# A change to a kernel

A Trainium2 kernel in raw Bass. Each change is traced through the code before it is run; then its result is given, and at the end why.

## The inputs

From the reference program:

~~~python
kernel_name = 'mk_macaron_d2_jaxref_r8_eb73b3'
~~~

The reference program's inputs, by name, type and shape:

~~~text
L0_attn_hidden_states: float32 [2, 512, 256]
L0_attn_Wq: float32 [256, 256]
L0_attn_bq: float32 [256]
L0_attn_Wk: float32 [128, 256]
L0_attn_bk: float32 [128]
L0_attn_Wv: float32 [128, 256]
L0_attn_bv: float32 [128]
L0_attn_Wo: float32 [256, 256]
L0_attn_bo: float32 [256]
L0_attn_rand_matrix: float32 [8, 16]
L0_ffn_wq_gate: int32 [704, 256]
L0_ffn_s_gate: float32 [704]
L0_ffn_wq_up: int32 [704, 256]
L0_ffn_s_up: float32 [704]
L0_ffn_wq_down: int32 [256, 704]
L0_ffn_s_down: float32 [256]
L1_attn_W_in: float32 [256, 8512]
L1_attn_conv_w: float32 [4352, 4]
L1_attn_conv_b: float32 [4352]
L1_attn_A: float32 [64]
L1_attn_D: float32 [64]
L1_attn_dt_bias: float32 [64]
L1_attn_norm_w: float32 [4096]
L1_attn_W_out: float32 [4096, 256]
L1_ffn_w_gate_up: float32 [2048, 256]
L1_ffn_w_proj: float32 [256, 1024]
~~~

## The kernel

This version passes the check below. Parts that the changes do not touch are left out, as marked.

~~~python
from contextlib import ExitStack
import concourse.bass as bass
import numpy as np
from concourse import mybir
fp32 = mybir.dt.float32
f32r = mybir.dt.float32r
bf16 = mybir.dt.bfloat16
i32 = mybir.dt.int32
ALU = mybir.AluOpType
ACT = mybir.ActivationFunctionType
AX = mybir.AxisListType
P = 128
BATCH, SEQ, DIM = 2, 512, 256
# ... lines 14 to 16 left out
HALF = 512
F0, F1 = 704, 1024
J0, J1 = (F0 + P - 1) // P, F1 // P
# ... lines 20 to 22 left out
NH, NKV, HD, RF = 16, 8, 16, 8
# ... lines 24 to 41 left out
class Ticks:
    def __init__(self, eng, u, offsets):
        self.v = {}
        for d in offsets:
            x = u + (d + 1 + CREDIT)
            self.v[d] = x if isinstance(x, int) else eng.snap(x)
    def at(self, d):
        return self.v[d]
class Chain:
    def __init__(self, sem):
        self.sem, self.n = sem, 0
    def step(self, ins):
        ins.then_inc(self.sem, 1)
        self.n += 1
        return self.n
    def wait(self, eng, n=None):
        eng.wait_ge(self.sem, self.n if n is None else n)
def macaron(nc, a, stages=6):
    ctx = ExitStack()
    with ctx:
# ... lines 62 to 64 left out
        def sem(name):
            if name not in sems:
                sems[name] = ctx.enter_context(nc.semaphore(name))
            return sems[name]
        X = sb("X", [P, TILES, DIM])
        W0 = sb("W0", [P, J0, WCOLS], i32)
        W0F = W0[:, :, :].bitcast(fp32)
        W1 = sb("W1", [P, J1, WCOLS], bf16)
        ring = sb("ring", [P, 2, WCOLS], f32r)
        XH = sb("XH", [P, DK, TOK], f32r)
        XL = sb("XL", [P, DK, TOK], f32r)
        HH = sb("HH", [P, 2, TOK], f32r)
        HL = sb("HL", [P, 2, TOK], f32r)
        ident = sb("ident", [P, P])
        identb = sb("identb", [P, P], bf16)
        ones = sb("ones", [P, P])
# ... lines 81 to 83 left out
        sGU = sb("sGU", [P, 2, J0])
# ... lines 85 to 121 left out
        SLICES = 2 * J0
        NS = NQ // SLICES
        SG_N = NS // GROUP
        QW = fa.take(J0, NS)
# ... lines 126 to 132 left out
        at = Arena()
# ... lines 134 to 139 left out
        ROB = at.take(2, NQK * HD)
# ... lines 141 to 160 left out
        XF = ma.take(DK, TOK)
# ... lines 162 to 183 left out
        ST = ma.take(2, 3, P)
        T1 = ma.take(2, 3 * P)
        YY = ma.take(2, SEQ)
        YG = ma.take(2, SEQ)
        YQ = ma.take(SEQ)
        YA = ma.take(2, SEQ)
# ... lines 190 to 202 left out
        pB = mp.take(TILES * SH)
        pC = mp.take(TILES * SH)
        pCST = mp.take(TOK)
        pCV = mp.take(4, SEQ)
        assert mp.at <= ma.at - (2 * DK * 2 * P + 2 * DIM + 2 * SEQ)
        block = ctx.enter_context(nc.Block())
        RING0, RING1 = [0, J0], [2 * J0, 2 * J0 + J1]
        J_OF = {0: (0, J0), 2: (J0, J0), 3: (2 * J0, J1), 5: (2 * J0 + J1, J1)}
        vs = Chain(sem("vector_step"))
        as_ = Chain(sem("scalar_step"))
        gs = Chain(sem("pool_step"))
        pe_ = Chain(sem("tensor_step"))
        bar = sem("stage_barrier")
        def barrier(eng, n):
            eng.drain().then_inc(bar, 1)
            eng.wait_ge(bar, 5 * n)
        def credit(eng, names):
            for n in names:
                eng.sem_inc(sem(n), CREDIT)
        def ln_vector(dve, call, xn):
            halves = (range(0, TILES // 2), range(TILES // 2, TILES))
            for half in halves:
# ... lines 225 to 230 left out
                dve.tensor_scalar(var[:, half[0]:half[-1] + 1], mv[:, half[0]:half[-1] + 1, 1], LN_EPS, None,
                                  ALU.add).then_inc(sem("ln_var"), 1)
            for n, half in enumerate(halves):
                dve.wait_ge(sem("ln_rstd"), 2 * call + n + 1)
                for t in half:
                    dve.tensor_scalar(xn[:, t, :], X[:, t, :], mv[:, t, 0:1], rstd[:, t:t + 1],
                                      ALU.subtract, ALU.mult).then_inc(sem("xn_ready"), 1)
# ... lines 238 to 242 left out
        def ln_tensor(pe, turn, xn):
            for t in range(TILES):
                n = t // 4
                pe.wait_ge(sem("xn_ready"), TILES * turn + t + 1)
                for k in range(DK):
                    mm = pe.transpose(ps[:, 4 + 2 * n + k, (t % 4) * P:(t % 4 + 1) * P],
                                      xn[:, t, k * P:(k + 1) * P], ident[:, :])
                if t % 4 == 3:
                    mm.then_inc(sem("xt_ready"), 1)
        def ln_split_scalar(act, turn, n):
            act.wait_ge(sem("xt_ready"), 2 * turn + n + 1)
# ... lines 254 to 256 left out
        def ln_split_vector(dve, turn, split, n):
# ... lines 258 to 279 left out
        def ffn_pool(pool, stage):
            c0, J = J_OF[stage]
            layer = 0 if J == J0 else 1
            def squares(c, tick):
                for n in range(2):
                    pool.wait_ge(sem(f"sq_ready{n}"), tick.at(-2 * J0))
                    pool.wait_ge(sem(f"sq_added{n}"), tick.at(-2 * J0 - 1))
                    pool.tensor_tensor(SQA[:, n, :], SQA[:, n, :], SQ[:, n, :],
                                       ALU.add).then_inc(sem(f"sq_added{n}"), 1)
# ... lines 289 to 294 left out
            def body(k):
                for par in range(2):
                    c = c0 + 2 * k + par
                    t = Ticks(pool, c, [0] + ([-2 * J0, -2 * J0 - 1] if layer else [-1]))
                    new = Ticks(pool, c + 2, [-2])
                    j = pool.snap(2 * k + (par + 2))
# ... lines 301 to 304 left out
                    if not layer:
                        ternary_round(pool, pool.snap(c), par, t)
            with pool.Fori(0, J // 2 - 1) as k:
                body(k)
            for par in range(2):
                c = c0 + J - 2 + par
                if layer:
                    squares(c, Ticks(pool, c, [-2 * J0, -2 * J0 - 1]))
                else:
                    ternary_round(pool, c, par, Ticks(pool, c, [-1, 0]))
        def ffn_tensor(pe, stage):
# ... lines 316 to 320 left out
            if stage == 3:
                pe.wait_ge(sem("ternary_kept"), J1)
# ... lines 323 to 361 left out
            if J == J1:
                for n in range(2):
                    pe.wait_ge(sem(f"sq_added{n}"), c0 - 2 * J0 + J + CREDIT)
                for t in range(TILES):
                    mm = pe.matmul(ps[:, 4, t:t + 1], SQA[:, t // 4, (t % 4) * P:(t % 4 + 1) * P],
                                   ones[:, 0:1], start=True, stop=True)
                mm.then_inc(sem("ssq_ready"), 1)
        def ffn_scalar(act, stage):
            c0, J = J_OF[stage]
            layer = 0 if J == J0 else 1
# ... lines 372 to 375 left out
            def tile(c, j, par):
                t = Ticks(act, c, [0, -2] + ([-2 * J0 - 1] if layer else []))
# ... lines 378 to 384 left out
                for n in range(2):
# ... lines 386 to 390 left out
                    if layer:
                        act.wait_ge(sem(f"sq_added{n}"), t.at(-2 * J0 - 1))
# ... lines 393 to 398 left out
        def ffn_vector(dve, stage):
            c0, J = J_OF[stage]
            layer = 0 if J == J0 else 1
            split = SPLITS[stage]
            ln_vector(dve, stage, XN)
            if stage == 0:
                dve.wait_ge(sem("w0_loaded"), 48)
                vs.step(dve.tensor_scalar(W0F, W0[:, :, :], -ZERO_POINT, None, ALU.add))
# ... lines 407 to 411 left out
            def tile(c, j, par):
                t = Ticks(dve, c, [0, -1] + ([-2 * J0 - 1] if layer else [-2]))
                for n in range(2):
                    dve.wait_ge(sem(f"sg_ready{n}"), t.at(0))
                    dve.wait_ge(sem(f"lo_ready{n}"), t.at(-1))
                    if layer:
                        dve.wait_ge(sem(f"sq_ready{n}"), t.at(-2 * J0 - 1))
                    dve.scalar_tensor_tensor(H32[:, n, :], ps[:, 5 + 2 * n, :],
                                             1.0 if layer else sGU[:, 1, ds(j, 1)], SG[:, n, :],
                                             ALU.mult, ALU.mult).then_inc(sem(f"h_ready{n}"), 1)
# ... lines 422 to 441 left out
            else:
                call = 0 if stage == 3 else 1
                dve.wait_ge(sem("ssq_ready"), call + 1)
                dve.tensor_scalar(ssq[:, :], ps[:, 4, 0:TILES], 1.0 / F1, F32_EPS, ALU.mult,
                                  ALU.add).then_inc(sem("ffn_ms"), 1)
# ... lines 447 to 462 left out
        def ternary_scales(dve, par, t):
# ... lines 464 to 467 left out
            dve.tensor_reduce(qgs, grp(QB[:, par, :]), AX.X, ALU.add, apply_absolute_value=True).then_inc(sem("q_sum"), 1)
            after("q_sum")
            with nc.allow_low_precision("the reference's scales are bfloat16"):
                dve.tensor_scalar(qgm, qgs, 1.0 / GROUP, None, ALU.mult).then_inc(sem("q_mean"), 1)
# ... lines 472 to 475 left out
            dve.tensor_scalar(qgt, qgs, 0.5 + 1.0 / 512, None, ALU.mult).then_inc(sem("q_limit"), 1)
        def ternary_values(dve, par, t):
# ... lines 478 to 483 left out
            dve.scalar_tensor_tensor(grp(QU), qb, -1.0, wide(qgt), ALU.mult, ALU.is_gt).then_inc(sem("q_below"), 1)
# ... lines 485 to 488 left out
            dve.tensor_tensor(qt, qt, wide(qgs), ALU.mult).then_inc(sem("q_value"), 1)
        def ternary_round(pool, slice_, par, t):
# ... lines 491 to 495 left out
            pool.tensor_tensor(out[:, ds(slice_, 1), :].squeeze(1), QB[:, par, :], QD, ALU.add).then_inc(sem("q_done"), 1)
# ... lines 497 to 527 left out
        def value_products(eng, q):
            sc = SC[:, q, :].rearrange("p (h g) -> p h g", g=NKV).unsqueeze(2).broadcast_to([P, NH, HD, NKV])
            v = AV[:, q, :].rearrange("p (g d) -> p d g", g=NKV).unsqueeze(1).broadcast_to([P, NH, HD, NKV])
            return eng.tensor_tensor(PR1[:, q, :].rearrange("p (h d g) -> p h d g", h=NH, d=HD), sc, v, ALU.mult)
        def att_vector(dve):
# ... lines 533 to 535 left out
            def did(ins, name):
                ins.then_inc(sem(name), 1)
            def rotate(t, tile0):
                need = lambda name: dve.wait_ge(sem(name), t.at(0))
                need("a_qkv")
                did(dve.tensor_tensor(AQK, ps[:, 1:3, 0:NQK * HD],
                                      BQ[:, 0:NQK * HD].unsqueeze(1).broadcast_to([P, 2, NQK * HD]), ALU.add), "a_qkb")
                need("a_qkb")
                for q in range(2):
# ... lines 545 to 548 left out
                    dve.tensor_tensor(heads(ROA[:, q, :]), qk, cs, ALU.mult)
                    dve.tensor_tensor(heads(ROB[:, q, :])[:, :, 0:h], qk[:, :, h:HD],
                                      sn[:, :, 0:h].broadcast_to([P, NQK, h]), ALU.mult)
                    ins = dve.tensor_tensor(heads(ROB[:, q, :])[:, :, h:HD], qk[:, :, 0:h],
                                            sn[:, :, h:HD].broadcast_to([P, NQK, h]), ALU.mult)
                did(ins, "a_r1")
                need("a_r1")
                did(dve.tensor_tensor(ROT, ROA, ROB, ALU.add), "a_rot")
                need("a_sq")
                did(dve.tensor_reduce(ANS, ROA.rearrange("p a (h e) -> p (a h) e", e=HD), AX.X, ALU.add), "a_ss")
                need("a_ss")
                did(dve.tensor_scalar(ANS, ANS, 1e-12, None, ALU.max), "a_ssm")
            def keep_values(t):
                need = lambda name: dve.wait_ge(sem(name), t.at(0))
                need("a_qkv")
                did(dve.tensor_tensor(AV, ps[:, 1:3, NQK * HD:QKV],
                                      BQ[:, NQK * HD:QKV].unsqueeze(1).broadcast_to([P, 2, NKV * HD]), ALU.add), "a_vb")
            def phases(t):
# ... lines 567 to 573 left out
                did(dve.tensor_tensor(phv[:, :, 0:RF], ps[:, 5, 0:2 * NQK * RF].rearrange("p (h e) -> p h e", e=RF),
                                      inv, ALU.mult), "a_ph")
                need("a_ph")
                did(dve.tensor_scalar(phv[:, :, RF:2 * RF], phv[:, :, 0:RF], float(np.pi / 2), None, ALU.add), "a_ph2")
                need("a_ph2")
                did(dve.tensor_scalar(KR, PH, 1.0 / TWO_PI, MAGIC, ALU.mult, ALU.add), "a_k1")
# ... lines 580 to 582 left out
                did(dve.scalar_tensor_tensor(PH, KR, -PI_HI, PH, ALU.mult, ALU.add), "a_m1")
                need("a_m1")
                did(dve.scalar_tensor_tensor(PH, KR, -PI_LO, PH, ALU.mult, ALU.add), "a_m2")
# ... lines 586 to 602 left out
            def sum_scores(q):
                return dve.tensor_reduce(SC[:, q, :], PR1[:, q, :].rearrange("p (s f) -> p s f", f=HD), AX.X, ALU.add)
            def sum_values(q, tile0):
                return dve.tensor_reduce(AO[:, ds(tile0 + q, 1), :].squeeze(1),
                                         PR1[:, q, :].rearrange("p (s g) -> p s g", g=NKV), AX.X, ALU.add)
# ... lines 608 to 611 left out
            with dve.Fori(0, PAIRS - 1) as k:
                t = Ticks(dve, k + 1, [-1, 0])
                rotate(t, dve.snap(2 * k + 2))
                attend(t, dve.snap(2 * k), -1)
# ... lines 616 to 618 left out
            for m in range(TILES // 2):
                dve.wait_ge(sem("y_ready"), m + 1)
                vs.step(dve.tensor_tensor(AT1[:, m % 2, :, :], ps[:, 4 + m, :].rearrange("p (a d) -> p a d", a=2),
                                          BO.unsqueeze(1).broadcast_to([P, 2, DIM]), ALU.add))
                vs.wait(dve)
                vs.step(dve.tensor_tensor(X[:, 2 * m:2 * m + 2, :], X[:, 2 * m:2 * m + 2, :], AT1[:, m % 2, :, :], ALU.add))
# ... lines 625 to 634 left out
        def att_scalar(act):
# ... lines 636 to 639 left out
            with act.Fori(0, PAIRS) as i:
# ... lines 641 to 649 left out
                act.activation(warm[:, 0:1], ones[:, 0:1], ACT.Sin)
# ... lines 651 to 656 left out
        def att_tensor(pe):
# ... lines 658 to 667 left out
            for i in range(PAIRS):
# ... lines 669 to 672 left out
                for q in range(2):
                    for r in range(3):
                        mm = pe.transpose(ps[:, 3 + q, r * P:(r + 1) * P], ROT[:, q, r * P:(r + 1) * P], ident[:, :])
# ... lines 676 to 682 left out
            for g in range(TILES // 2):
                pe.wait_ge(sem("y_loaded"), 16 * (g // 2 + 1))
                for q in range(2):
                    for k in range(DK):
                        mm = pe.transpose(ps[:, g, (2 * q + k) * P:(2 * q + k + 1) * P],
                                          YIN[:, 2 * g + q, k * P:(k + 1) * P], ident[:, :])
# ... lines 689 to 695 left out
        def att_sync(sp):
            pieces = aod.rearrange("(b h g q d) -> b g q h d", b=BATCH, h=NH, g=CHUNKS, d=HD)
            rows = aod.rearrange("(b m p f) -> b p m f", b=BATCH, p=P, f=DIM)
            with sp.Fori(0, BATCH) as b:
                for half in range(2):
                    sp.wait_ge(sem("a_ao"), Ticks(sp, 2 * b + half, [0]).at(0))
                    for q in range(2):
                        g = 2 * half + q
                        sp.dma_start(pieces[ds(b, 1), g, :, :, :].squeeze(0),
                                     AO[:, ds(sp.snap(CHUNKS * b + g), 1), :].squeeze(1)
                                     .rearrange("p (h d) -> p h d", d=HD)).then_inc(sem("ao_stored"), 16)
                sp.wait_ge(sem("ao_stored"), sp.snap(16 * CHUNKS * b + 16 * CHUNKS))
                sp.dma_start(YIN.rearrange("p (b m) f -> p b m f", b=BATCH)[:, ds(b, 1), :, :].squeeze(1),
                             rows[ds(b, 1), :, :, :].squeeze(0)).then_inc(sem("y_loaded"), 16)
        MIX_CREDITS = {
            "tensor": ["m_x", "m_z", "m_xt", "m_st", "m_pi", "m_py", "m_out"],
            "scalar": ["m_cv", "m_xs", "m_sz", "m_e", "m_ex", "m_wos", "m_wh", "m_xk"],
            "vector": ["m_diff", "m_c1", "m_c2", "m_conv", "m_mm", "m_s1", "m_s2", "m_s3",
                       "m_t1", "m_t2", "m_t3", "m_yg"],
            "pool": ["m_xw", "m_sq", "m_ya", "m_wl", "m_sub"],
            "sync": [],
        }
        UNITS = CT
        DMA_U = 16
        def mix_sync(sp):
            sp.dma_start(BCW, a["w_bc"]).then_inc(sem("mp_loaded"), 16)
            sp.dma_start(DTW, a["w_dt"]).then_inc(sem("mp_loaded"), 16)
            sp.dma_start(DTB, a["dt_bias"].unsqueeze(0).broadcast_to([P, SH])).then_inc(sem("mp_loaded"), 16)
            sp.dma_start(AB, a["A"].unsqueeze(0).broadcast_to([P, SH])).then_inc(sem("mp_loaded"), 16)
            sp.dma_start(CVP, a["conv"]).then_inc(sem("mp_loaded"), 16)
            sp.dma_start(DP, a["D"]).then_inc(sem("mp_loaded"), 16)
# ... lines 727 to 730 left out
            for b in range(BATCH):
# ... lines 732 to 741 left out
                for par in range(2):
                    free = Ticks(sp, b * UNITS + par, [-2]).at(-2)
                    load_zx(par, par, free)
                    load_csb(par, par, free)
                def pair(k, last):
                    snap = lambda x: x if isinstance(x, int) else sp.snap(x)
                    tile = [snap(2 * k + par) for par in range(2)]
                    free = [Ticks(sp, b * UNITS + 2 * k + par, [-2, 0]) for par in range(2)]
                    used = [t.at(0) for t in free]
                    free = [t.at(-2) for t in free]
                    for par in range(2):
                        if not last:
                            next_tile = sp.snap(2 * k + (2 + par))
                            load_zx(par, next_tile, used[par])
                        sp.wait_ge(sem("m_e"), free[par])
                        sp.dma_start(CSE[:, par, :], rows(tile[par]).unsqueeze(1)
                                     .broadcast_to([2, SP, SEQ])).then_inc(sem(f"cse_loaded{par}"), 16)
                        if not last:
                            load_csb(par, next_tile, used[par])
                    for par in range(2):
                        sp.wait_ge(sem("m_wos"), free[par])
                        sp.dma_start(WO[:, par, :],
                                     a["w_out"][ds(tile[par], 1), :, :].squeeze(0)).then_inc(sem(f"wo_loaded{par}"), 16)
                with sp.Fori(0, UNITS // 2 - 1) as k:
                    pair(k, False)
                pair(UNITS // 2 - 1, True)
        def mix_prep_vector(dve):
# ... lines 769 to 773 left out
            def step(ins):
                vs.step(ins)
                vs.wait(dve)
            dve.wait_ge(sem("dtp_ready"), 1)
            step(dve.tensor_tensor(th(pA), th(ps[:, 0, :]), wide(DTB), ALU.add))
            step(dve.tensor_scalar(pB, pA, 0.0, None, ALU.max))
            dve.scalar_tensor_tensor(pC, pB, -2.0, pA, ALU.mult, ALU.add).then_inc(sem("prep_vector"), 1)
            dve.wait_ge(sem("prep_scalar"), 1)
            dve.tensor_scalar(pA, pC, 1.0, None, ALU.add).then_inc(sem("prep_vector"), 1)
            dve.wait_ge(sem("prep_vector"), 2)
            step(dve.tensor_scalar(pDA, pA, -1.0, 1e-30, ALU.add, ALU.max))
            step(dve.reciprocal(pDA, pDA))
            step(dve.tensor_tensor(pDA, pDA, pC, ALU.mult))
            step(dve.scalar_tensor_tensor(pC, pA, 1.0, pC, ALU.is_equal, ALU.mult))
            dve.wait_ge(sem("prep_scalar"), 2)
            step(dve.tensor_tensor(pDA, pDA, pCS, ALU.mult))
            step(dve.tensor_tensor(pDA, pDA, pC, ALU.add))
            step(dve.tensor_tensor(flat(DT), pDA, pB, ALU.add))
            dve.tensor_tensor(th(pDA), DT, wide(AB), ALU.mult).then_inc(sem("prep_vector"), 1)
# ... lines 793 to 801 left out
            for s in (1, 2, 3):
                for i in range(4):
                    w = CVP[:, CT + i // 2, TAPS - 1 - s:TAPS - s]
                    ins = dve.scalar_tensor_tensor(pCV[:, i, s:SEQ], ps[:, 1 + i, 0:SEQ - s], w, pCV[:, i, s:SEQ],
                                                   ALU.mult, ALU.add)
                    if s < 3:
                        vs.step(ins)
                    else:
                        ins.then_inc(sem("bc_conv"), 1)
# ... lines 811 to 813 left out
            step(dve.tensor_tensor(flat(DEC), flat(DEC), flat(DT), ALU.mult))
            dve.wait_ge(sem("g_ready"), 1)
            dve.tensor_tensor(GM.rearrange("p (a c) i -> p a c i", a=2),
                              ps[:, 3:5, :].rearrange("p a (c i) -> p a c i", i=P),
                              tri[:, :].unsqueeze(1).unsqueeze(1).broadcast_to([P, 2, CHUNKS, P]),
                              ALU.mult).then_inc(sem("prep_done"), 1)
# ... lines 820 to 851 left out
        def mix_prep_tensor(pe):
# ... lines 853 to 867 left out
            pe.matmul(ps[:, 6, :], ones[:, :], pDA, start=True, stop=True)
            pe.matmul(ps[:, 5, :], tri[:, :], pDA, start=True, stop=True).then_inc(sem("cs_ready"), 1)
            pe.wait_ge(sem("cs_kept"), 1)
            for t in range(TILES):
                mm = pe.transpose(ps[0:SH, 7 * (t // 4), (t % 4) * P:(t % 4 + 1) * P],
                                  pCS[:, t * SH:(t + 1) * SH], ident[:, :])
            mm.then_inc(sem("cst_turned"), 1)
            pe.wait_ge(sem("bc_done"), 4)
            for t in range(TILES):
                mm = pe.transpose(ps[:, 1 + t // 4, (t % 4) * P:(t % 4 + 1) * P], BT[:, t * P:(t + 1) * P], ident[:, :])
            mm.then_inc(sem("btk_turned"), 1)
            for t in range(TILES):
                mm = pe.matmul(ps[:, 3 + t // 4, (t % 4) * P:(t % 4 + 1) * P], BT[:, t * P:(t + 1) * P],
                               CTm[:, t * P:(t + 1) * P], start=True, stop=True)
            mm.then_inc(sem("g_ready"), 1)
# ... lines 883 to 894 stand in the diff
                def project(par, bank, col):
                    n = 0
                    for k in range(DK):
# ... lines 898 to 909 left out
                def turn_x(par, t):
                    pe.wait_ge(sem("m_xs"), t.at(0))
                    pe.wait_ge(sem("m_xk"), t.at(-1))
                    for c in range(CHUNKS):
                        mm = pe.transpose(ps[:, BXT, c * P:(c + 1) * P], XS[:, par, c * P:(c + 1) * P], ident[:, :])
# ... lines 915 to 939 left out
                def product(par, t):
                    pe.wait_ge(sem("m_yg"), t.at(0))
                    pe.wait_ge(sem("m_wos"), t.at(0))
                    for c in range(CHUNKS):
                        mm = pe.matmul(ps[:, BO0 + c // 2, (c % 2) * DIM:(c % 2 + 1) * DIM],
                                       YG[:, par, c * P:(c + 1) * P], WOS[:, par, :],
                                       start=False, stop=True, skip_group_check=True)
                    mm.then_inc(sem("m_out"), 1)
                u0 = b * UNITS
                def pair(k, last):
                    u = u0 + 2 * k
                    t = [Ticks(pe, u + par, [-1, 0]) for par in range(2)]
                    if not last:
                        nxt = [Ticks(pe, u + 2 + par, [-1, 0]) for par in range(2)]
                    if not last:
                        project_x(0, nxt[0])
                    states(1, t[1])
                    if not last:
                        project_z(0, nxt[0])
                    inter(0, t[0])
                    intra(0, t[0])
                    if not last:
                        project_x(1, nxt[1])
                    inter(1, t[1])
                    intra(1, t[1])
                    if not last:
                        turn_x(0, nxt[0])
                    product(0, t[0])
                    if not last:
                        project_z(1, nxt[1])
# ... lines 970 to 980 stand in the diff
                def steady():
                    if b:
                        pe.wait_ge(sem("mix_out"), b)
                    for o in range(2):
                        pe.matmul(ps[:, BO0 + o, :], zerob[:, 0:P], zerob[:, :], start=True, stop=True)
                    with pe.Fori(0, UNITS // 2 - 1) as k:
                        pair(k, False)
                    pair(UNITS // 2 - 1, True)
                def finish():
                    pe.wait_ge(sem("m_ya"), (b + 1) * UNITS + CREDIT)
# ... lines 991 to 997 stand in the diff
                def keep_high(par, t, loads):
                    act.wait_ge(sem(f"zx_loaded{par}"), loads)
                    act.wait_ge(sem("m_z"), t.at(-2))
                    act.activation(WH[:, par, :, :], WZX[:, par, :, :], ACT.Copy).then_inc(sem("m_wh"), 1)
                first = 16 * (b * UNITS // 2 + 1)
                def exponentials(par, diff, used):
                    act.wait_ge(sem("m_diff"), diff)
                    act.wait_ge(sem("m_mm"), used)
                    act.activation(EX[:, par, :, :], CSB[:, par, :, :], ACT.Exp).then_inc(sem("m_ex"), 1)
                def last_tap(par, t, tile):
                    w = CVP[:, ds(tile, 1), :].squeeze(1)
                    act.wait_ge(sem("m_x"), t.at(0))
                    act.wait_ge(sem("m_xs"), t.at(-2))
                    act.nop(nofuse=True)
                    act.activation(CV[:, par, :], ps[:, BX, :], ACT.Identity, bias=w[:, TAPS:TAPS + 1],
                                   scale=w[:, TAPS - 1:TAPS]).then_inc(sem("m_cv"), 1)
                def pair(k, last):
                    snap = lambda x: x if isinstance(x, int) else act.snap(x)
                    ts = [Ticks(act, b * UNITS + 2 * k + par, [-2, 0, 2]) for par in range(2)]
                    tile = [snap(2 * k + par) for par in range(2)]
                    loads = snap(k * 16 + first)
                    def keep_next(par):
                        if not last:
                            keep_high(par, Ticks(act, b * UNITS + 2 * k + 2 + par, [-2]), act.snap(k * 16 + (first + 16)))
                    def keep_turned(par):
                        act.wait_ge(sem("m_xt"), ts[par].at(0))
                        act.wait_ge(sem("m_py"), ts[par].at(-2))
                        act.activation(XTK[:, par, :], ps[:, BXT, :], ACT.Copy).then_inc(sem("m_xk"), 1)
                    def silu_x(par):
                        act.wait_ge(sem("m_conv"), ts[par].at(0))
                        act.wait_ge(sem("m_t2"), ts[par].at(-2))
                        act.activation(XS[:, par, :], CV[:, par, :], ACT.Silu).then_inc(sem("m_xs"), 1)
                    def silu_z(par):
                        act.wait_ge(sem("m_z"), ts[par].at(0))
                        act.wait_ge(sem("m_yg"), ts[par].at(-2))
                        act.activation(SZ[:, par, :], ps[:, BZ, :], ACT.Silu).then_inc(sem("m_sz"), 1)
                    act.activation(warm[:, 0:1], ones[:, 0:1], ACT.Silu)
# ... lines 1035 to 1042 stand in the diff
                    act.activation(warm[:, 1:2], ones[:, 0:1], ACT.Exp)
                    for par in range(2):
                        t, now = ts[par], ts[par].at(0)
                        act.wait_ge(sem(f"cse_loaded{par}"), loads)
                        act.wait_ge(sem("m_t1"), t.at(-2))
                        act.activation(EE[:, par, :], CSE[:, par, :], ACT.Exp).then_inc(sem("m_e"), 1)
                        act.wait_ge(sem(f"wo_loaded{par}"), loads)
                        act.wait_ge(sem("m_out"), t.at(-2))
                        act.nop(nofuse=True)
                        act.activation(WOS[:, par, :], WO[:, par, :], ACT.Copy,
                                       scale=NP_[:, ds(tile[par], 1)] if not isinstance(tile[par], int)
                                       else NP_[:, tile[par]:tile[par] + 1]).then_inc(sem("m_wos"), 1)
                    keep_next(1)
                    if not last:
# ... lines 1057 to 1063 stand in the diff
                        act.wait_ge(sem("prep_done"), 3)
                    last_tap(0, Ticks(act, b * UNITS, [-2, 0]), 0)
                    for par in range(2):
                        t = Ticks(act, b * UNITS + par, [-2, 0])
                        exponentials(par, t.at(0), t.at(-2))
                def steady():
# ... lines 1070 to 1076 stand in the diff
            for n in range(2):
                ins = pool.tensor_tensor(XL[:, :, n * HALF:(n + 1) * HALF], XF[:, :, n * HALF:(n + 1) * HALF],
# ... lines 1079 to 1084 stand in the diff
                    pool.tensor_tensor(WL[:, par, :, :], WZX[:, par, :, :], WH[:, par, :, :].bitcast(fp32),
                                       ALU.subtract).then_inc(sem("m_wl"), 1)
                def differences(par, head, loads):
                    pool.wait_ge(sem(f"csb_loaded{par}"), loads)
                    v = CSB[:, par, :, :].rearrange("p h (c i) -> p h c i", i=P)
                    pool.tensor_tensor(v, v, CSJ[:, b * CHUNKS:(b + 1) * CHUNKS, ds(head, 2)].rearrange("p c h -> p h c")
                                       .unsqueeze(3).broadcast_to([P, 2, CHUNKS, P]), ALU.subtract).then_inc(sem("m_sub"), 1)
                first = 16 * (b * UNITS // 2 + 1)
                def weigh(par, t, head):
                    pool.wait_ge(sem("m_xk"), t.at(0))
                    pool.wait_ge(sem("m_st"), t.at(-2))
                    pool.tensor_tensor(
                        XW[:, par, :].rearrange("p (c h e) -> p c h e", c=3, h=2),
# ... lines 1098 to 1127 stand in the diff
                        pool.wait_ge(sem("dec_arg"), 1)
                    for par in range(2):
                        differences(par, 2 * par, first)
                    if b == 0:
# ... lines 1132 to 1151 stand in the diff
            def batch(b):
                def bound(par, t):
                    dve.wait_ge(sem("m_sub"), t.at(0))
                    dve.tensor_scalar(CSB[:, par, :, :], CSB[:, par, :, :], EXP_MAX, None, ALU.min).then_inc(sem("m_diff"), 1)
                def weights(par, t):
# ... lines 1157 to 1159 left out
                    dve.tensor_tensor(MM[:, par, :, :], EX[:, par, :, :], g.unsqueeze(1).broadcast_to([P, 2, SEQ]),
                                      ALU.mult).then_inc(sem("m_mm"), 1)
# ... lines 1162 to 1165 left out
                def next_state(c, par, t, head):
                    dve.wait_ge(sem((None, "m_s1", "m_s2")[c]), t.at(0))
                    for h in range(2):
                        part = slice(h * SP, (h + 1) * SP)
                        ins = dve.scalar_tensor_tensor(ST[:, par, c, part], ST[:, par, c - 1, part],
                                                       CD[:, b * CHUNKS + c, ds(head + h, 1)],
                                                       ps[:, BST, c * P + h * SP:c * P + (h + 1) * SP],
                                                       ALU.mult, ALU.add)
                    ins.then_inc(sem((None, "m_s2", "m_s3")[c]), 1)
                def skip(par, t, tile):
                    dve.wait_ge(sem("m_py"), t.at(0))
                    dve.wait_ge(sem("m_yg"), t.at(-2))
                    dve.scalar_tensor_tensor(YY[:, par, :], XS[:, par, :], DP[:, ds(tile, 1)], ps[:, BPY, :],
                                             ALU.mult, ALU.add).then_inc(sem("m_t2"), 1)
                def decay(par, t):
                    dve.wait_ge(sem("m_pi"), t.at(0))
                    dve.wait_ge(sem("m_e"), t.at(0))
                    dve.tensor_tensor(T1[:, par, :], ps[:, BPI, 0:3 * P], EE[:, par, P:SEQ], ALU.mult).then_inc(sem("m_t1"), 1)
                def both(par, t):
                    dve.wait_ge(sem("m_t2"), t.at(0))
                    dve.wait_ge(sem("m_t1"), t.at(0))
                    dve.tensor_tensor(YY[:, par, P:SEQ], YY[:, par, P:SEQ], T1[:, par, :], ALU.add).then_inc(sem("m_t3"), 1)
                def gate(par, t):
                    dve.wait_ge(sem("m_t3"), t.at(0))
                    dve.wait_ge(sem("m_sq"), t.at(-2))
                    dve.wait_ge(sem("m_out"), t.at(-2))
                    dve.tensor_tensor(YG[:, par, :], YY[:, par, :], SZ[:, par, :], ALU.mult).then_inc(sem("m_yg"), 1)
                def tap(s, par, t, tile):
                    name = (None, "m_c1", "m_c2", "m_conv")[s]
                    dve.wait_ge(sem((None, "m_cv", "m_c1", "m_c2")[s]), t.at(0))
                    dve.scalar_tensor_tensor(CV[:, par, s:SEQ], ps[:, BX, 0:SEQ - s],
                                             CVP[:, ds(tile, 1), TAPS - 1 - s:TAPS - s].squeeze(1), CV[:, par, s:SEQ],
                                             ALU.mult, ALU.add).then_inc(sem(name), 1)
                u0 = b * UNITS
                def pair(k, last):
                    snap = lambda x: x if isinstance(x, int) else dve.snap(x)
                    t0, t1 = [Ticks(dve, u0 + 2 * k + par, [-2, -1, 0]) for par in range(2)]
                    tile = [snap(2 * k + par) for par in range(2)]
                    head = [snap(4 * k + 2 * par) for par in range(2)]
                    if not last:
                        n0, n1 = [Ticks(dve, u0 + 2 * k + 2 + par, [0]) for par in range(2)]
                        next_tile = [dve.snap(2 * k + (2 + par)) for par in range(2)]
                    weights(0, t0)
                    if not last:
                        bound(0, n0)
# ... lines 1211 to 1219 stand in the diff
                    next_state(1, 1, t1, head[1])
                    if not last:
                        tap(2, 0, n0, next_tile[0])
                    next_state(2, 1, t1, head[1])
                    if not last:
                        tap(3, 0, n0, next_tile[0])
                    decay(0, t0)
# ... lines 1227 to 1235 stand in the diff
                    if not last:
# ... lines 1237 to 1243 stand in the diff
                    for par in range(2):
                        for s in (1, 2, 3):
                            tap(s, par, first[par], par)
                def steady():
                    with dve.Fori(0, UNITS // 2 - 1) as k:
                        pair(k, False)
                    pair(UNITS // 2 - 1, True)
                def finish():
                    dve.wait_ge(sem("mix_ss"), b + 1)
                    dve.tensor_scalar(ssq[:, 0:CHUNKS], ps[:, BPY, 0:CHUNKS], 1.0 / INNER, LN_EPS, ALU.mult,
                                      ALU.add).then_inc(sem("mix_ms"), 1)
                    dve.wait_ge(sem("mix_rms"), b + 1)
                    for c in range(CHUNKS):
                        t = b * CHUNKS + c
                        vs.step(dve.scalar_tensor_tensor(X[:, t, :], ps[:, BO0 + c // 2, (c % 2) * DIM:(c % 2 + 1) * DIM],
# ... lines 1259 to 1265 stand in the diff
                credit(eng, table.get(who, []))
        @block.sync
        def _(sp):
# ... lines 1269 to 1272 left out
            early = J0 * NS // C1
# ... lines 1274 to 1299 left out
            barrier(sp, 6)
            sp.dma_start(a["out"].rearrange("(t p) d -> p t d", p=P), X[:, :, :]).then_inc(sem("out_stored"), 16)
            sp.wait_ge(sem("out_stored"), 16)
        @block.gpsimd
        def _(pool):
            credits(pool, "pool")
            ins = pool.memset(ident[:, :], 0.0)
            pool.memset(ones[:, :], 1.0).then_inc(sem("consts"), 1)
            pool.memset(zerob[:, :], 0.0)
            pool.memset(mhalf[:, :], -0.5)
            pool.drain().then_inc(sem("pool_made"), 1)
            pool.wait_ge(sem("pool_made"), 1)
            pool.affine_select(out=ident[:, :], in_=ident[:, :], compare_op=ALU.not_equal, fill=1.0, base=0,
                               pattern=[[-1, P]], channel_multiplier=1)
            pool.affine_select(out=tri[:, :], in_=ones[:, :], compare_op=ALU.is_ge, fill=0.0, base=0,
# ... lines 1315 to 1317 left out
            pool.tensor_copy(identb[:, :], ident[:, :])
# ... lines 1319 to 1331 left out
            if stages > 3:
                ln_pool(pool, 3)
                pool.wait_ge(sem("ternary_kept"), J1)
# ... lines 1335 to 1412 left out
def layouts(i):
# ... lines 1414 to 1416 left out
    def tiles(gate, up, down, J, fill):
        F = gate.shape[0]
        out = np.full((P, J, WCOLS), fill, gate.dtype)
        for j in range(J):
            n = min(P, F - j * P)
            for g, w in enumerate((gate, up)):
# ... lines 1423 to 1426 left out
    z["w0"] = tiles(i["L0_ffn_wq_gate"], i["L0_ffn_wq_up"], i["L0_ffn_wq_down"], J0, int(ZERO_POINT))
    s = np.zeros((2, J0 * P), np.float32)
    s[0, :F0], s[1, :F0] = i["L0_ffn_s_gate"], i["L0_ffn_s_up"]
    z["s_gu"] = c(s.reshape(2, J0, P).transpose(2, 0, 1))
# ... lines 1431 to 1441 left out
    lay = lambda t: c(np.tile(t, (BATCH, 1)).reshape(TILES, P, HD).transpose(1, 0, 2))
# ... lines 1443 to 1459 left out
def kernel(**inputs):
# ... lines 1461 to 1469 left out
    return r.results[0]["out_x"].reshape(BATCH, SEQ, DIM)
~~~

## The check

Each version is built for the chip and then run in the instruction-level simulator with its race detector on. The run must end, and the outputs must be finite and agree with the reference within bounds. A version can fail by a data race, a semaphore race, a deadlock, NaN or inf, wrong values, a read of memory that it has not written, or a refusal by the build. The simulator fills memory that was never written with NaN and refuses most reads of bytes that still belong to an earlier tile.

## Change 1, to the kernel above

~~~diff
--- before.py
+++ after.py
@@ -883,12 +883,13 @@
         BX, BZ, BXT, BST, BPI, BPY, BO0 = 0, 1, 2, 3, 4, 5, 6
         def in_turn(batch):
             parts = [batch(b) for b in range(BATCH)]
-            for b, (prologue, steady, finish) in enumerate(parts):
-                prologue()
+            for b, (start, turn, steady, finish) in enumerate(parts):
+                start()
                 if b:
-                    parts[b - 1][2]()
+                    parts[b - 1][3]()
+                turn()
                 steady()
-            parts[-1][2]()
+            parts[-1][3]()
         def mix_tensor(pe):
             pe.wait_ge(sem("prep_done"), 3)
             def batch(b):
@@ -970,11 +971,12 @@
                         turn_x(1, nxt[1])
                         states(0, nxt[0])
                     product(1, t[1])
-                def prologue():
+                def start():
                     for par in range(2):
                         t = Ticks(pe, u0 + par, [-1, 0])
                         project_x(par, t)
                         project_z(par, t)
+                def turn():
                     turn_x(0, Ticks(pe, u0, [-1, 0]))
                     turn_x(1, Ticks(pe, u0 + 1, [-1, 0]))
                     states(0, Ticks(pe, u0, [-1, 0]))
@@ -991,7 +993,7 @@
                     for c in range(CHUNKS):
                         mm = pe.matmul(ps[:, BPY, c:c + 1], YA[:, b, c * P:(c + 1) * P], ones[:, 0:1], start=True, stop=True)
                     mm.then_inc(sem("mix_ss"), 1)
-                return prologue, steady, finish
+                return start, turn, steady, finish
             in_turn(batch)
         def mix_scalar(act):
             def batch(b):
@@ -1035,8 +1037,8 @@
                     keep_next(0)
                     silu_x(0)
                     last_tap(1, ts[1], tile[1])
+                    keep_turned(0)
                     silu_z(0)
-                    keep_turned(0)
                     silu_x(1)
                     silu_z(1)
                     keep_turned(1)
@@ -1057,7 +1059,7 @@
                         last_tap(0, Ticks(act, b * UNITS + 2 * k + 2, [-2, 0]), act.snap(2 * k + 2))
                         exponentials(0, ts[0].at(2), ts[0].at(0))
                         exponentials(1, ts[1].at(2), ts[1].at(0))
-                def prologue():
+                def start():
                     for par in range(2):
                         keep_high(par, Ticks(act, b * UNITS + par, [-2]), first)
                     if b == 0:
@@ -1070,7 +1072,7 @@
                     with act.Fori(0, UNITS // 2 - 1) as k:
                         pair(k, False)
                     pair(UNITS // 2 - 1, True)
-                return prologue, steady, lambda: None
+                return start, lambda: None, steady, lambda: None
             in_turn(batch)
         def mix_pool(pool):
             pool.wait_ge(sem("m_xh"), 2)
@@ -1079,6 +1081,15 @@
                                          XH[:, :, n * HALF:(n + 1) * HALF].bitcast(fp32), ALU.subtract)
             ins.then_inc(sem("m_xl"), 1)
             pool.wait_ge(sem("m_xl"), 1)
+            def add_squares(b, par, t):
+                pool.wait_ge(sem("m_yg"), t.at(0))
+                pool.wait_ge(sem("m_ya"), t.at(-1))
+                pool.tensor_tensor(YQ, YG[:, par, :], YG[:, par, :], ALU.mult).then_inc(sem("m_sq"), 1)
+                pool.wait_ge(sem("m_sq"), t.at(0))
+                pool.tensor_tensor(YA[:, b, :], YA[:, b, :], YQ, ALU.add).then_inc(sem("m_ya"), 1)
+            def last_squares(b):
+                for par in range(2):
+                    add_squares(b, par, Ticks(pool, (b + 1) * UNITS - 2 + par, [-1, 0]))
             def batch(b):
                 def keep_low(par, t):
                     pool.wait_ge(sem("m_wh"), t.at(0))
@@ -1098,30 +1109,21 @@
                         XTK[:, par, 0:3 * P].rearrange("p (c h e) -> p c h e", c=3, h=2),
                         DEC[:, b * CHUNKS:b * CHUNKS + 3, ds(head, 2)].unsqueeze(3).broadcast_to([P, 3, 2, SP]),
                         ALU.mult).then_inc(sem("m_xw"), 1)
-                def add_squares(par, t):
-                    pool.wait_ge(sem("m_yg"), t.at(0))
-                    pool.wait_ge(sem("m_ya"), t.at(-1))
-                    pool.tensor_tensor(YQ, YG[:, par, :], YG[:, par, :], ALU.mult).then_inc(sem("m_sq"), 1)
-                    pool.wait_ge(sem("m_sq"), t.at(0))
-                    pool.tensor_tensor(YA[:, b, :], YA[:, b, :], YQ, ALU.add).then_inc(sem("m_ya"), 1)
-                def pair(k, left):
+                def pair(k, more):
                     snap = lambda x: x if isinstance(x, int) else pool.snap(x)
                     ts = [Ticks(pool, b * UNITS + 2 * k + par, [-1, 0]) for par in range(2)]
-                    if left:
-                        nxt = [Ticks(pool, b * UNITS + 2 * k + 2 + par, [-2, 0]) for par in range(2)]
-                        head = [snap(4 * k + (4 + 2 * par)) for par in range(2)]
-                        keep_low(1, nxt[1])
-                    if left > 1:
+                    nxt = [Ticks(pool, b * UNITS + 2 * k + 2 + par, [-2, 0]) for par in range(2)]
+                    head = [snap(4 * k + (4 + 2 * par)) for par in range(2)]
+                    keep_low(1, nxt[1])
+                    if more:
                         keep_low(0, Ticks(pool, b * UNITS + 2 * k + 4, [0]))
                         for par in range(2):
                             differences(par, snap(4 * k + (8 + 2 * par)), snap(k * 16 + (first + 32)))
-                    if left:
-                        weigh(0, nxt[0], head[0])
-                    add_squares(0, ts[0])
-                    if left:
-                        weigh(1, nxt[1], head[1])
-                    add_squares(1, ts[1])
-                def prologue():
+                    weigh(0, nxt[0], head[0])
+                    add_squares(b, 0, ts[0])
+                    weigh(1, nxt[1], head[1])
+                    add_squares(b, 1, ts[1])
+                def start():
                     for par in range(2):
                         keep_low(par, Ticks(pool, b * UNITS + par, [0]))
                     if b == 0:
@@ -1132,20 +1134,24 @@
                         pool.wait_ge(sem("prep_done"), 3)
                         pool.memset(YA, 0.0).then_inc(sem("ya_zero"), 1)
                         pool.wait_ge(sem("ya_zero"), 1)
+                    else:
+                        last_squares(b - 1)
                     for par in range(2):
                         differences(par, 4 + 2 * par, first + 16)
                     keep_low(0, Ticks(pool, b * UNITS + 2, [0]))
+                def turn():
                     for par in range(2):
                         weigh(par, Ticks(pool, b * UNITS + par, [-2, 0]), 2 * par)
                 def steady():
                     with pool.Fori(0, UNITS // 2 - 2) as k:
-                        pair(k, 2)
-                    pair(UNITS // 2 - 2, 1)
+                        pair(k, True)
+                    pair(UNITS // 2 - 2, False)
                 def finish():
-                    pair(UNITS // 2 - 1, 0)
+                    if b == BATCH - 1:
+                        last_squares(b)
                     pool.wait_ge(sem("mix_ms"), b + 1)
                     pool.tensor_tensor(rstd[:, 0:CHUNKS], ssq[:, 0:CHUNKS], mhalf[:, 0:CHUNKS], ALU.pow).then_inc(sem("mix_rms"), 1)
-                return prologue, steady, finish
+                return start, turn, steady, finish
             in_turn(batch)
         def mix_vector(dve):
             dve.wait_ge(sem("prep_done"), 3)
@@ -1211,9 +1217,9 @@
                     first_state(0, t0)
                     weights(1, t1)
                     next_state(1, 0, t0, head[0])
+                    next_state(2, 0, t0, head[0])
                     if not last:
                         bound(1, n1)
-                    next_state(2, 0, t0, head[0])
                     first_state(1, t1)
                     if not last:
                         tap(1, 0, n0, next_tile[0])
@@ -1227,9 +1233,9 @@
                     skip(0, t0, tile[0])
                     both(0, t0)
                     gate(0, t0)
+                    decay(1, t1)
                     if not last:
                         tap(1, 1, n1, next_tile[1])
-                    decay(1, t1)
                     if not last:
                         tap(2, 1, n1, next_tile[1])
                     skip(1, t1, tile[1])
@@ -1237,7 +1243,7 @@
                         tap(3, 1, n1, next_tile[1])
                     both(1, t1)
                     gate(1, t1)
-                def prologue():
+                def start():
                     first = [Ticks(dve, u0 + par, [0]) for par in range(2)]
                     for par in range(2):
                         bound(par, first[par])
@@ -1259,7 +1265,7 @@
                                                          rstd[:, c:c + 1], X[:, t, :], ALU.mult, ALU.add))
                     vs.wait(dve)
                     dve.sem_inc(sem("mix_out"), 1)
-                return prologue, steady, finish
+                return start, lambda: None, steady, finish
             in_turn(batch)
         def credits(eng, who):
             for table in (FFN_CREDITS, ATT_CREDITS, MIX_CREDITS):
~~~

### Trace

1. Hunks in order.
 - `in_turn`: parts become four pieces, run as `start(b)`, `finish(b-1)`, `turn(b)`, `steady(b)`.
 - Tensor: `prologue` is cut in two. `start` holds the projections into banks BX=0 and BZ=1; `turn` holds `turn_x(0)`, `turn_x(1)` into BXT=2 and `states(0)` into BST=3.
 - Scalar `pair`: `keep_turned(0)` (reads BXT, writes XTK, waits m_xt and m_py, raises m_xk) moves ahead of `silu_z(0)` (reads BZ, writes SZ, waits m_z and m_yg, raises m_sz).
 - Scalar returns: `prologue` is renamed, and `turn` is empty.
 - Pool: `add_squares` is hoisted with argument b. The last pair of squares becomes `last_squares`, placed in the next `start`, or in `finish` for the last batch; `weigh` moves to `turn`.
 - Vector `pair`: `next_state(2, 0)` goes before `bound(1)`, and `decay(1)` before `tap(1, 1)`. Returns are renamed.

2. Four-way `in_turn`. Every engine returns four items: tensor and pool `start, turn, steady, finish`; scalar `start, lambda, steady, lambda`; vector `start, lambda, steady, finish`. Index 3 is `finish` in all of them. For b=0 no finish runs between `start` and `turn`, so each engine's batch 0 order is the old prologue followed by steady. The unpacking is sound.

3. Tensor, batch 0, u0=0. The queue order is project_x(0), project_z(0), project_x(1), project_z(1), turn_x(0), turn_x(1), states(0), then the fills of BO0, then `pair(0)`. This matches the old order for b=0.

4. Scalar, batch 0. `start` does keep_high(0), keep_high(1), `last_tap(0, ...)` and the exponentials. In `pair(0)` the order is now keep_next(0), silu_x(0), last_tap(1), keep_turned(0), silu_z(0). Question: can keep_turned(0) be satisfied before silu_z(0) has run? Its wait is `act.wait_ge(sem("m_xt"), ts[par].at(0))`, which for u=0 is 1+CREDIT. The credit list for "tensor" includes m_xt, giving CREDIT, so one real increment is needed, from the tensor engine's `turn_x(0)`.

5. What must the tensor engine finish before `turn_x(0)` at b=0? project_z(1) precedes it. `silu_z` reads `ps[:, BZ, :]` for either parity, so both units use the single bank 1. project_z(1) overwrites the bank holding unit 0's z product. The bodies of project_x and project_z are in lines left out, so their waits are not printed. Can the required ordering come from elsewhere? A wait before project_x(1) for bank 0 concerns the taps of unit 0 (m_conv), which vector raises from `m_cv`, `m_c1`, `m_c2`. None of these comes after silu_z(0): the m_cv for unit 0 is from `last_tap(0)` in scalar `start`, before the pair. Nothing else before project_z(1) can stand for silu_z(0), so the earlier kernel needs a wait on m_sz for the previous unit there.

6. Printed support for that wait: scalar credits include "m_sz", which is only useful to a wait at a negative offset, and the tensor ticks are made with `[-1, 0]`. The printed `gate` has no wait on m_sz. For unit 1 the tick -1 is 1+CREDIT, so project_z(1) needs the increment of silu_z(0) itself, beyond the credit.

7. Closing the circle with values at b=0:
 - Scalar: keep_turned(0) waits m_xt ≥ 1+CREDIT while m_xt = CREDIT.
 - Tensor: project_z(1) waits m_sz ≥ 1+CREDIT while m_sz = CREDIT.
 - The only producer of m_sz for unit 0 is silu_z(0), now behind keep_turned(0) in the scalar stream.
 - The producer of m_xt for unit 0 is turn_x(0), behind project_z(1) in the tensor stream.
 Each engine has one instruction stream that takes its waits in order; the Trainium skill's PSUM page calls the ScalarE queue strict FIFO, and its TensorE page allows only LDWEIGHTS to be pulled ahead, with matmuls in program order. Neither waiting instruction can be passed. Before the change, silu_z(0) came first, needing only m_z of project_z(0), so project_z(1) was released and turn_x(0) followed.

8. Do the earlier steps of this scalar pair get through? silu_x(0) waits m_conv for unit 0, raised by `tap(3, 0, ...)` in vector `start`. last_tap(1) waits m_x of unit 1 from project_x(1), which sits before project_z(1). Both engines therefore arrive at the circle, on every schedule.

9. Steady trip for comparison, say k=5. The tensor order in `pair` is project_z(0, nxt), ..., turn_x(0, nxt), product(0), project_z(1, nxt), ... so turn_x(0) precedes project_z(1), and scalar's new order fits. The misfit is confined to the start of each batch, where project_z(1) stands before turn_x(0). Batch 0 already meets it.

10. If no m_sz wait existed, project_z(1) on bank 1 would run unordered against silu_z(0)'s read. That would be a race, but it would have been one in the passing kernel too, so the hang reading is the consistent one.

11. Pool. `last_squares(0)` covers units UNITS-2 and UNITS-1 with ticks -1 and 0, the same units as the old `pair(UNITS // 2 - 1, 0)`. It waits m_yg of the last gates, which vector issues in steady(0). The multiply and the add remain joined by m_sq, and successive adds by m_ya. Tensor `finish` waits m_ya for (b+1)*UNITS+CREDIT, which last_squares raises in start(1) before pool waits mix_ms. No circle appears there.

12. Pool `weigh` in `turn` for b=1 waits m_xk, raised by scalar in steady(1); scalar's finish is empty, so nothing there holds it. Pool finish(0) needs mix_ms from vector finish(0), which follows vector start(1). That start needs the m_cv of unit 1 of the new batch, raised by last_tap(1), which precedes keep_turned(0). That part holds.

13. Vector swaps. `next_state(2, 0)` waits m_s2 raised by the preceding `next_state(1, 0)`. `decay(1)` waits m_pi and m_e of unit 1, and `tap(1, 1)` feeds project_x of a later unit only. T1 is held per parity. Nothing here is met before batch 0's circle.

14. `gate` reads SZ without a printed m_sz wait. silu_z(0) no longer precedes m_xk, but `decay` waits m_e at tick 0, which scalar raises after both silu_z, and m_t1 orders it through `both` into `gate`. That read stays covered.

15. Weighing: the earliest and schedule-independent fault is the circle between keep_turned(0) on scalar and project_z(1) on tensor at b=0. Its m_sz wait is unseen, but the single BZ bank forces it. The forecast is that the run stops in the mixer stage with tensor and scalar waiting on each other.

Verdict before the run: it deadlocks (chance of passing: 5 in 100).

### Result

The version deadlocked.

~~~text
DeadlockException: Deadlock detected!
simulate(): machine quiescent with 17 timeline(s) still parked — deadlock:
  Core 0: ACT waits for PE, PE waits for ACT.
  The program has branches, so an instruction said to be still to come may never run.
  Core 0: ACT is stuck at I-1460 (EventSemaphore, just before kernel.py:1027): m_xt (Sem209) is 2 and must be >= 3. PE I-4119 (Matmult, kernel.py:915) would add 1, but comes 10 instructions after I-4108, where PE is stuck; 7 more instructions would add to it.
  Core 0: PE is stuck at I-4108 (Matmult, kernel.py:901): m_sz (Sem179) is 2 and must be >= 3. ACT I-1464 (Activation, kernel.py:1035) would add 1, but comes 3 instructions after I-1460, where ACT is stuck; 7 more instructions would add to it.
  Core 0: SP is stuck at I-4751 (FusedRegOps, just before kernel.py:757): m_e (Sem122) is 2 and must be >= 3. ACT I-1479 (Activation, k
~~~

## Trying a fix

Step 7 found this circle. ACT I-1460 is keep_turned(0): m_xt is 2, needs 3 from turn_x(0) at PE I-4119. PE I-4108 is the Matmult of project_z(1): m_sz is 2, needs 3 from silu_z(0) at ACT I-1464. The SP line is cut.

~~~diff
--- before.py
+++ after.py
@@ -976,7 +976,9 @@
                         t = Ticks(pe, u0 + par, [-1, 0])
                         project_x(par, t)
-                        project_z(par, t)
+                        if par == 0:
+                            project_z(par, t)
                 def turn():
                     turn_x(0, Ticks(pe, u0, [-1, 0]))
+                    project_z(1, Ticks(pe, u0 + 1, [-1, 0]))
                     turn_x(1, Ticks(pe, u0 + 1, [-1, 0]))
                     states(0, Ticks(pe, u0, [-1, 0]))
~~~

Each batch now issues turn_x(0), project_z(1), turn_x(1), states(0), the order of the steady trip, so keep_turned(0) can pass before silu_z(0) releases BZ. Both batches use these functions. In batch 1, project_z(1) now follows finish(0), which needs last_squares(0); nothing printed before those squares needs the second m_z. Counts and tile space stay the same. The left-out waits of load_zx and project_z are the main risk. Chance of passing: 86 in 100.

The patched version passed the check.

The run confirms that the message's circle is gone and that no second fault stood behind it in the simulator (the patched version was not run on a chip). This is a cure, and the scalar swap stays. It gives up the overlap of batch 1's `project_z(1)` with the wait for the last squares, since it now follows `finish(0)`. Putting `silu_z(0)` back ahead of `keep_turned(0)` would also open this circle, but it takes the scalar swap back. The worry over `load_zx` and `project_z` rested on left-out lines.

## Why change 1 failed

The deciding rule, from the code and the message, is that each engine meets its waits in stream order; the Trainium skill's PSUM page calls the ScalarE queue strict FIFO, and its TensorE page lets only LDWEIGHTS be pulled ahead. Before the change, `silu_z(0)` stood ahead of `keep_turned(0)`, so bank BZ was released before scalar waited for the turned x. A chip would hang likewise (not run).

The trace in hindsight. Step 7 decided it, and its values held.

Step 6 is false in "only useful to a wait at a negative offset": `Ticks` adds CREDIT at every offset, and the credited `m_t3` is awaited by `gate` at `t.at(0)`. The credit was therefore no proof of the `m_sz` wait. Step 13 is false in "feeds project_x of a later unit only": `tap(1, 1)` raises `m_c1`, awaited by `tap(2, 1)`, and the chain ends in `m_conv`, awaited by `silu_x`.

Steps 5, 6 and 10 rested on the left-out bodies of project_x and project_z; the result settles that PE waits on `m_sz` there. Steps 11 to 13 found no second circle, and the patched version passed with those pool and vector moves in place.

To carry over. When two waits swap places on one engine, trace the first trip against the other engine's prologue as well as its steady loop: a single PSUM bank reused there can make the prologue need the very instruction that was moved later.
